# A change to a kernel

A Trainium2 kernel in raw Bass. Each change is traced through the code before it is run; then its result is given, and at the end why.

## The inputs

From the reference program:

~~~python
kernel_name = 'mk_prb_d2_jaxref_r8_a083d4'
~~~

The reference program's inputs, by name, type and shape:

~~~text
L0_attn_hidden_states: float32 [8, 256, 512]
L0_attn_Wqkv: float32 [512, 544]
L0_attn_Wo: float32 [512, 512]
L0_ffn_A: float32 [4, 16, 512]
L0_ffn_B: float32 [4, 512, 16]
L0_ffn_Wr: float32 [4, 512]
L1_attn_Wq: float32 [512, 16, 32]
L1_attn_bq: float32 [16, 32]
L1_attn_Wk: float32 [512, 16, 1]
L1_attn_bk: float32 [16, 1]
L1_attn_Wv: float32 [512, 16, 1]
L1_attn_bv: float32 [16, 1]
L1_ffn_gate_wq: int32 [1792, 512]
L1_ffn_gate_scale: float32 [1792]
L1_ffn_up_wq: int32 [1792, 512]
L1_ffn_up_scale: float32 [1792]
L1_ffn_down_wq: int32 [512, 1792]
L1_ffn_down_scale: float32 [512]
~~~

## The kernel

This version passes the check below. Parts that the changes do not touch are left out, as marked.

~~~python
import math
from contextlib import ExitStack
import numpy as np
import concourse.bass as bass
from concourse import mybir
P = 128
BATCH, SEQ, HID = 8, 256, 512
NH, HD = 32, 16
CHUNK = 512
NCH = BATCH * SEQ // CHUNK
NT = CHUNK // P
NK = HID // P
NB = CHUNK // SEQ
HG = 4
NHG = NH // HG
NE, LR = 4, 16
INTER = 1792
NI = INTER // P
EPS = 1e-5
SCALE = HD ** -0.5
LORA_SCALE = 16.0 / math.sqrt(16.0)
PART_Q = [0, 0, 1, 0, 2, 1]
PART_K = [0, 1, 0, 2, 0, 1]
R_ALIBI = 6 * HD
R_MAX = R_ALIBI + 6
ROWS = R_MAX + 3
TOKC = 2 * HD + NE + NE * LR
C_V, C_L, C_M = HD, 2 * HD, 2 * HD + NE
C1 = 3 * HD
VC = 3 * HD + 1
XS = 256.0
HS = 2.0 ** -17
TR = 4
NJ = SEQ // TR
JT = P // TR
XSLOTS = 6
PSLOTS = 6
F32, BF16, F16, I32 = mybir.dt.float32, mybir.dt.bfloat16, mybir.dt.float16, mybir.dt.int32
ALU = mybir.AluOpType
ACT = mybir.ActivationFunctionType
AX = mybir.AxisListType
def max_groups():
    out, j = [], 0
    while j < NJ:
        n = 8
        while j + n > NJ or n * TR * (j + n) > 512:
            n -= 1
        out.append((j, n))
        j += n
    return out
N_FFN = 2 * NK + 4
MAXG = max_groups()
NMG = len(MAXG)
COST = {"xT0": 1.05, "tok": 1.8, "kT": 0.25, "q": 3.5, "pv": 0.65, "attT": 0.5, "out": 4.4, "xT1": 0.95, "tok1": 1.15,
        "gate": 1.75, "up": 1.75, "half": 3.05, "down": 3.05}
def cost(step):
    if step[0] == "exp":
        return 0.22 if step[3] == 1 else 0.44
    if step[0] == "max":
        j0, count = MAXG[step[2]]
        return 0.06 + count * max(0.085, TR * (j0 + count) / 2400 + 0.015)
    return COST.get(step[0], 0.0)
def item(step, due=None, after=None, gap=0.0):
    return step, due, after, gap
class Order:
    def __init__(self):
        self.now, self.end, self.steps = 0.0, {}, []
    def put(self, step):
        start = self.now
        self.now += cost(step)
        self.end[step] = self.now
        self.steps.append((self.now, step))
    def ready(self, it):
        step, due, after, gap = it
        if after is None:
            return 0.0
        return self.end[after] + gap if after in self.end else math.inf
    def merge(self, timed, filler, ahead):
        timed, filler = [list(t) for t in timed], [list(f) for f in filler]
        open_half = None
        while any(timed) or any(filler):
            heads = [t for t in timed if t and (self.ready(t[0]) <= self.now)
                     and not (open_half and t[0][0][0] in ("xT1", "tok1"))]
            heads.sort(key=lambda t: t[0][1])
            fill = [f for f in filler if f and self.ready(f[0]) <= self.now
                    and not (open_half and f[0][0][0] in B_STEPS and f[0][0] != open_half)]
            if heads and heads[0][0][1] <= self.now:
                track = heads[0]
            elif fill:
                track = fill[0]
            elif heads and heads[0][0][1] <= self.now + ahead:
                track = heads[0]
            else:
                waits = [max(self.ready(t[0]), t[0][1] - ahead) for t in timed if t] + [self.ready(f[0]) for f in filler if f]
                assert min(waits) < math.inf, [t[0] for t in timed + filler if t]
                self.now = min(w for w in waits if w > self.now)
                continue
            step = track.pop(0)[0]
            self.put(step)
            if step[0] == "half":
                open_half = ("down",) + step[1:]
            if step == open_half:
                open_half = None
B_STEPS = ("xT1", "tok1", "gate", "up", "half", "down")
KEPT = 3
LAST = 2 * NCH - 1
def attention_track(i, t0, slot, tail=None):
# ... lines 108 to 118 left out
    return out
def max_track(i, t0, t1):
    first = ("gather", i)
    total = sum(cost(("max", i, n)) for n in range(NMG))
    out, spent = [], 0.0
    for n in range(NMG):
        out += [item(("max", i, n), t0 + (t1 - t0) * spent / total, first if n == 0 else None, 12.0 if i > 1 else 0.0)]
        spent += cost(("max", i, n))
    return out + [item(("nm", i), t1)]
def query_track(c, t0, t1):
    steps = [(("x_load", c), ("mix", c - 1), 0.0)] + [(("ln0", c, t), ("x_load", c) if t == 0 else None, 2.5) for t in range(NT)]
    steps += [(("xn0", c, t), ("ln0", c, t), 2.0) for t in range(NT)]
    steps += [(("xT0", c, t), ("xn0", c, t), 1.2) for t in range(NT)]
    steps += [(("tok", c, 0), ("xT0", c, 1), 0.8), (("q", c, 0), ("xT0", c, 3), 0.8), (("tok", c, 1), None, 0.0),
              (("q", c, 1), None, 0.0), (("kT", c), ("tok", c, 1), 3.0), (("q", c, 2), None, 0.0), (("q", c, 3), None, 0.0)]
    total = sum(cost(s[0]) for s in steps)
    out, spent = [], 0.0
    for step, after, gap in steps:
        out.append(item(step, t0 + (t1 - t0) * spent / total, after, gap))
        spent += cost(step)
    return out
def tail_items(i):
    c, t0 = i // 2, 2 * (i % 2)
    out = [item(("attT", i, 0), None, ("pv", i, NHG - 1), 1.8), item(("attT", i, 1)), item(("attT", i, 2)),
           item(("out", i, 0), None, ("attT", i, 2), 0.9), item(("ln1", c, t0)), item(("out", i, 1)),
           item(("ln1", c, t0 + 1))]
    return out
def norm_items(i):
    c, t0 = i // 2, 2 * (i % 2)
    blocked = ("up", c - 1, NI - 1)
    out = []
    for t in (t0, t0 + 1):
        out += [item(("xn1", c, t), None, blocked if (c and t == 0) else ("ln1", c, t), 0.0 if c and t == 0 else 2.0)]
    out += [item(("xT1", c, t), None, ("xn1", c, t), 1.2) for t in (t0, t0 + 1)]
    return out + [item(("tok1", c, i % 2), None, ("xT1", c, t0 + 1), 2.0)]
def gate_up(c):
    out = []
    for n in range(NI):
        out += [item(("gate", c, n), None, ("xT1", c, 3) if n == 0 else None, 2.0), item(("up", c, n))]
        if n in (1, 2, 3, 4):
            out += [item(("att%d" % n, c))]
    return out
def down(c):
    out = []
    for t in range(NT):
        out += [item(("half", c, t), None, ("up", c, NI - 1) if t == 0 else None, 0.0), item(("down", c, t))]
    return out
def at_due(items, t0, t1):
    total = sum(cost(it[0]) for it in items) + 0.01
    out, spent = [], 0.0
    for step, due, after, gap in items:
        out.append(item(step, t0 + (t1 - t0) * spent / total, after, gap))
        spent += cost(step)
    return out
def schedule():
    o = Order()
    for s in [("start",), ("x_load", 0), ("consts",)]:
        o.put(s)
    o.now = 8.0
    for t in range(NT):
        o.put(("ln0", 0, t))
        o.now += 0.9
        if t:
            o.put(("xn0", 0, t - 1))
            o.now += 0.7
    o.put(("xn0", 0, NT - 1))
    o.put(("tables",))
    for s in [("xT0", 0, t) for t in range(NT)]:
        o.put(s)
    o.now += 1.0
    for s in [("tok", 0, 0), ("q", 0, 0), ("tok", 0, 1), ("q", 0, 1), ("mix", 0), ("kT", 0),
              ("q", 0, 2), ("store", 2), ("q", 0, 3), ("store", 3), ("gather", 0)]:
        o.put(s)
    t = o.now
    o.merge([max_track(0, t + 12.0, t + 26.0), query_track(1, t + 14.0, t + 34.0)[1:],
             [item(("x_load", 1), t), item(("gather", 1), t + 1.0)]], [], 0.0)
    for c in range(NCH):
        t = o.now
        timed = []
        kept = down(c - 2)[-KEPT:] if c >= 2 else []
        chain = []
        load = [item(("x1_load", c, 0)), item(("x1_load", c, 1))]
        late = ([item(("x1_load", c, 2), None, ("down", c - 1, 0), 4.0), item(("x1_load", c, 3), None, ("down", c - 1, 1), 4.0)] if c else
                [item(("x1_load", c, 2)), item(("x1_load", c, 3))])
        if c:
            tail = tail_items(2 * c - 1)
            load[0] = item(load[0][0], None, kept[-1][0] if kept else None)
            chain += tail[:3] + [item(("mix", c))] + tail[3:] + norm_items(2 * c - 1) + load + gate_up(c - 1) + down(c - 1)[:-KEPT] + late
        else:
            chain += [item(("late_loads",), t + 1.0)] + [item(("ffn_load", n), t + 10.0 + 4.0 * n) for n in range(N_FFN)]
            timed_loads = [item(s[0], t + 20.0) for s in load + late] + [item(("setup",), t + 50.0)]
        query = query_track(c + 1, 0, 1) if c and c + 1 < NCH else []
        total = sum(cost(it[0]) for it in chain + kept + query)
        total += sum(cost(("exp", 0, 0, w)) for w in range(3)) * 2 * NHG + 2 * NHG * cost(("pv", 0, 0))
        total += sum(cost(("max", 0, n)) for n in range(NMG)) * (2 if c + 1 < NCH else 1)
        total += sum(cost(it[0]) for it in tail_items(0) + norm_items(0))
        total = max(total, 2 * NHG * 4.6)
        slot = total / (2 * NHG)
        half = total / 2
        timed += [attention_track(2 * c, t, slot) + attention_track(2 * c + 1, t + half, slot)]
        for b in range(NB):
            if 2 * c + b < LAST:
                timed += [max_track(2 * c + b + 1, t + half * b + 13.0, t + half * (b + 1) - 7.0)]
        if query:
            timed += [query_track(c + 1, t + 0.12 * total, t + 0.45 * total)]
        timed += [at_due(tail_items(2 * c), t + half + 0.7 * slot, t + half + 2.5 * slot)
                  + at_due(norm_items(2 * c), t + total - 3.5 * slot, t + total - 0.5 * slot)]
# ... lines 226 to 235 left out
TIMED = schedule()
STEPS = [step for _, step in TIMED]
LAG = {"ACT": {"store": 5.0, "gather": 5.5, "gate": 0.1, "up": 1.9, "mix": 1.0},
# ... lines 239 to 241 left out
def order_of(engine):
    lag = LAG[engine]
    return [step for _, step in sorted(TIMED, key=lambda ts: ts[0] + lag.get(ts[1][0], 0.0))]
POOL_OF = {"xT0": "A", "tok": "A", "kT": "A", "q": "A", "pv": "A", "attT": "A", "out": "A",
           "xT1": "B", "tok1": "B", "gate": "B", "up": "B", "half": "B", "max": "M", "exp": "E"}
USE = {}
# ... lines 248 to 250 left out
def build(nc, x, wqkv, wo, lora_a, lora_b, wr, wq1, bq1, wk1, bk1, wv1, bv1,
          gate_w, gate_s, up_w, up_s, down_w, down_s, q_rows, k_cols, mask, ident_f, ident_b, tri, out):
    with ExitStack() as ctx:
        def sb(name, shape, dt):
            return ctx.enter_context(nc.sbuf_tensor(name, shape, dt))
        def sem(name):
            return ctx.enter_context(nc.semaphore(name))
        def bank(name):
            return ctx.enter_context(nc.psum_tensor(name, [P, 512], F32))
# ... lines 260 to 281 left out
        xa = sb("xa", [P, NT, HID], F32)
        xT = xa[:, :, :].rearrange("p t (k n) -> p t k n", k=NK)
        st0 = sb("st0", [P, NT, 6], F32)
        mv0 = sb("mv0", [P, NT, 2], F32)
        rs0 = sb("rs0", [P, NT], F32)
# ... lines 287 to 312 left out
        grk = sb("grk", [P, NT, NE], F32)
        x1 = sb("x1", [P, XSLOTS, HID], F32)
        st1 = sb("st1", [P, NT, 6], F32)
        mv1 = sb("mv1", [P, NT, 2], F32)
# ... lines 317 to 323 left out
        o1 = sb("o1", [P, NT, HD], F32)
        hbuf = sb("hbuf", [P, 2, NI, CHUNK], F16)
        S = hbuf[:, 1, NI - 4:NI, :].rearrange("p i n -> p (i n)").bitcast(F32)\
            .rearrange("p (t d e) -> p t d e", t=NT, d=HD)
        ebuf = sb("ebuf", [P, 2, CHUNK], F32)
        hf = sb("hf", [P, 2, CHUNK], F32)
        w48f = ebuf[:, 0, 0:NK * C1].rearrange("p (k n) -> p k n", k=NK)
        sprod = ebuf[:, 1, 0:NI]
        spare = hbuf[:, :, NI - 5, :].bitcast(F32)
        m1 = spare[:, 1, 0:2 * NT * HD].rearrange("p (a t d) -> p a t d", a=2, t=NT)
        den1 = spare[:, 1, 2 * NT * HD:3 * NT * HD].rearrange("p (t d) -> p t d", t=NT)
        ytmp = hf[:, 0, :]
        bq_st = ytmp.rearrange("p (d h) -> p d h", h=NH)
        w48r = hf[:, 1, 0:NK * C1].rearrange("p (k n) -> p k n", k=NK)
        pos_nat = probs[0:3 * NH, 0, 0, 0:SEQ].bitcast(BF16)
        pos_perm = probs[0:3 * NH, 1, 0, 0:SEQ].bitcast(BF16)
        BANKS = {k: [bank(f"{k}_bank0"), bank(f"{k}_bank1")] for k in "ABME"}
        s_x = [sem(f"x_tile{t}_loaded") for t in range(NT)]
        s_id, s_wt, s_wq, s_const = sem("identity_loaded"), sem("wtok_loaded"), sem("wq_loaded"), sem("constants_loaded")
        s_tri, s_wo, s_w1 = sem("tri_loaded"), sem("wo_loaded"), sem("layer1_small_loaded")
        s_qrow, s_posin, s_pos, s_posq = sem("slope_rows"), sem("pos_loaded"), sem("pos_permuted"), sem("pos_rows_placed")
        s_init, s_ffn = sem("pool_constants_set"), sem("ffn_weights_loaded")
        s_tab = sem("mask_tables_ready")
        s_cmax, s_call, s_wprep = sem("scale_product_ready"), sem("scale_maximum_ready"), sem("layer1_operands_ready")
        s_var0, s_eps0, s_rs0, s_xn0 = sem("variance0"), sem("variance0_plus_eps"), sem("rstd0"), sem("xn0_ready")
        s_var1, s_eps1, s_rs1, s_xn1 = sem("variance1"), sem("variance1_plus_eps"), sem("rstd1"), sem("xn1_ready")
        FULL = {k: [sem(f"{k}_bank0_full"), sem(f"{k}_bank1_full")] for k in "ABME"}
        FREE = {k: [sem(f"{k}_bank0_used"), sem(f"{k}_bank1_used")] for k in "ABME"}
        s_qh, s_qm, s_qp = sem("q_high"), sem("q_middle"), sem("q_low")
        s_qd = [sem(f"q_tile{m}_in_dram") for m in range(NK)]
        s_gather = [sem(f"q_batch{b}_gathered") for b in range(NB)]
        s_kc = sem("k_columns_ready")
        s_gd, s_ge, s_gated = sem("gate_differences"), sem("gate_exp"), sem("lora_middle_gated")
        s_norm = sem("attention_normalised")
        s_nmp = sem("max_parts_ready")
        s_nmrow = [sem(f"max_rows_placed{b}") for b in range(NB)]
        s_lo01, s_lo2 = sem("probs_low_by_pool"), sem("probs_low_by_vector")
        s_x1 = [sem(f"x1_slot{n}_loaded") for n in range(XSLOTS)]
        s_xh = sem("xs_high_ready")
        s_o1, s_x1o = sem("attention1_ready"), sem("attention1_added")
        s_sd, s_se, s_att1 = sem("scores1_ready"), sem("scores1_exp"), sem("attention1_done")
        s_sig, s_hh, s_hl = sem("gate_tanh"), sem("h_high_ready"), sem("h_low_ready")
        s_y = sem("y_ready")
        s_out = [sem(f"y_slot{n}_stored") for n in range(XSLOTS)]
        d_v = sem("vector_chain")
        def at_least(eng, s, v):
            if v > 0:
                eng.wait_ge(s, v)
        def psum(*step):
            kind, n = USE[step]
            return BANKS[kind][n % 2]
        def full(*step):
            kind, n = USE[step]
            return FULL[kind][n % 2]
        def free(*step):
            kind, n = USE[step]
            return FREE[kind][n % 2]
        def wait_full(eng, *step):
            kind, n = USE[step]
            eng.wait_ge(FULL[kind][n % 2], n // 2 + 1)
        def wait_free(eng, *step):
            kind, n = USE[step]
            at_least(eng, FREE[kind][n % 2], n // 2)
        def wait_used(eng, *step):
            kind, n = USE[step]
            eng.wait_ge(FREE[kind][n % 2], n // 2 + 1)
        def run(engine, steps):
            for name, *args in order_of(engine):
                if name in steps:
                    steps[name](*args)
        x_v = x.rearrange("(c t p) h -> c p t h", p=P, t=NT)
        out_v = out.rearrange("(c t p) h -> c p t h", p=P, t=NT)
        q_dram = nc.dram_tensor("q_parts", [2, NH * HD, 3, NB, SEQ], BF16).ap()
        block = ctx.enter_context(nc.Block())
        kp = "(k p) n -> p k n"
        layer1_small = [(wq1_st, wq1.rearrange("(k p) d h -> p k d h", p=P)),
                        (bq_st, bq1.partition_broadcast(P)),
                        (bias48[:, HD:2 * HD], bk1.partition_broadcast(P)),
                        (bias48[:, 2 * HD:C1], bv1.partition_broadcast(P)),
                        (w48f[:, :, HD:2 * HD], wk1.rearrange(kp, p=P)),
                        (w48f[:, :, 2 * HD:C1], wv1.rearrange(kp, p=P)),
                        (sg[:, :], gate_s), (su[:, :], up_s), (dsb[:, :], down_s.partition_broadcast(P))]
        N_GATHER = len(PART_Q)
        def store_tile(eng, c, m):
            eng.wait_ge(s_qp, c * NK + m + 1)
            eng.dma_start(q_dram[c % 2, m * P:(m + 1) * P, :, :, :],
                          qs[:, m % 2, :, :].rearrange("p a (b t) -> p a b t", b=NB)).then_inc(s_qd[m], 16)
        def gather_heads(eng, i, tiles, parts, g0):
            c, b = i // 2, i % 2
            for m in tiles:
                eng.wait_ge(s_qd[m], 16 * (c + 1))
            h0, h1 = 8 * tiles[0], 8 * (tiles[-1] + 1)
            for g, part in enumerate(parts, g0):
                eng.dma_start(qq[HD * g:HD * g + HD, b, h0:h1, :],
                              q_dram[c % 2, h0 * HD:h1 * HD, part, b, :].rearrange("(h d) t -> d h t", d=HD))\
                   .then_inc(s_gather[b], 16)
        @block.sync
        def _(sp):
            def x_load(c):
                if c:
                    wait_full(sp, "q", c - 1, NK - 1)
                for t in range(NT):
                    sp.dma_start(xa[:, t, :], x_v[c][:, t, :]).then_inc(s_x[t], 16)
                    if c == 0 and t == 0:
                        sp.dma_start(identf[:, :], ident_f).then_inc(s_id, 16)
            def consts():
                sp.dma_start(kc[:, :, R_ALIBI:ROWS], k_cols).then_inc(s_const, 16)
                sp.dma_start(identb[:, :], ident_b).then_inc(s_const, 16)
                sp.dma_start(maskb[:, :], mask).then_inc(s_const, 16)
                sp.dma_start(pos_nat, q_rows[3:6, :, 0:SEQ].rearrange("a h t -> (a h) t")).then_inc(s_posin, 16)
                for b in range(NB):
                    sp.dma_start(qq[R_ALIBI:R_ALIBI + 3, b, :, :], q_rows[0:3, :, 0:SEQ]).then_inc(s_qrow, 16)
            def tables():
                sp.wait_ge(s_pos, 1)
                for b in range(NB):
                    for a in range(3):
                        sp.dma_start(qq[R_ALIBI + 3 + a:R_ALIBI + 4 + a, b, :, :],
                                     pos_perm[a * NH:(a + 1) * NH, :]).then_inc(s_posq, 16)
            def q(c, m):
                if c or m < 2:
                    store_tile(sp, c, m)
            def gather(i):
                c, b = i // 2, i % 2
                if i == 0:
                    gather_heads(sp, 0, (0, 1), PART_Q, 0)
                    gather_heads(sp, 0, (2, 3), PART_Q[0:3], 0)
                    return
                if c:
                    wait_full(sp, "exp", i - 2, NHG - 1, 2)
                gather_heads(sp, i, (0, 1, 2, 3), PART_Q, 0)
            def late_loads():
                sp.dma_start(wo_sb[:, 0:NK, :], wo.rearrange(kp, p=P)).then_inc(s_wo, 16)
                sp.dma_start(wo_sb[0:NE * LR, NK, :], lora_b).then_inc(s_wo, 16)
                for dst, src in layer1_small:
                    sp.dma_start(dst, src).then_inc(s_w1, 16)
            def nm(i):
                b = i % 2
                sp.wait_ge(s_nmp, i + 1)
                for part in range(3):
                    sp.dma_start(qq[R_MAX + part:R_MAX + part + 1, b, :, :].rearrange("o h (r j) -> o (h r) j", r=TR),
                                 nmp[:, b, part, :]).then_inc(s_nmrow[b], 16)
            def x1_load(c, t):
                T = NT * c + t
                at_least(sp, s_out[T % XSLOTS], 16 * (T // XSLOTS))
                sp.dma_start(x1[:, T % XSLOTS, :], x_v[c][:, t, :]).then_inc(s_x1[T % XSLOTS], 16)
            def down(c, t):
                T = NT * c + t
                sp.wait_ge(s_y, T + 1)
                sp.dma_start(out_v[c][:, t, :], x1[:, T % XSLOTS, :]).then_inc(s_out[T % XSLOTS], 16)
            run("SP", {"x_load": x_load, "consts": consts, "tables": tables, "q": q, "gather": gather,
                       "late_loads": late_loads, "nm": nm, "x1_load": x1_load, "down": down})
            for n in range(XSLOTS):
                sp.wait_ge(s_out[n], 16 * len(range(n, NT * NCH, XSLOTS)))
        @block.gpsimd
        def _(pool):
            def start():
                pool.memset(mhalf[:, :], -0.5).then_inc(s_init, 1)
                pool.memset(vv[:, :, :, 3 * HD:VC], 1.0).then_inc(s_init, 1)
                pool.wait_ge(s_init, 2)
                pool.memset(wo_sb[NE * LR:P, NK, :], 0.0).then_inc(s_init, 1)
                pool.wait_ge(s_init, 3)
                pool.memset(midz[:, :, NE * LR:P], 0.0).then_inc(s_init, 1)
                pool.wait_ge(s_init, 4)
            def ffn_load(n):
                k = n // 2
                if n < 2 * NK:
                    pool.dma_start(wgu[:, n % 2, k, :], (gate_w, up_w)[n % 2][k * P:(k + 1) * P, :]).then_inc(s_ffn, 16)
                else:
                    cols = slice((n - 2 * NK) * INTER, (n - 2 * NK + 1) * INTER)
                    pool.dma_start(wd[:, :, :].rearrange("p i n -> p (i n)")[:, cols], down_w[:, cols]).then_inc(s_ffn, 16)
            def rstd(n, t, s_var, mv, rs, s_eps, s_rs):
                pool.wait_ge(s_var, n + 1)
                pool.tensor_scalar(rs[:, t:t + 1], mv[:, t, 1:2], EPS, None, ALU.add).then_inc(s_eps, 1)
                pool.wait_ge(s_eps, n + 1)
                pool.tensor_tensor(rs[:, t:t + 1], rs[:, t:t + 1], mhalf[:, t:t + 1], ALU.pow).then_inc(s_rs, 1)
            def ln0(c, t):
                rstd(NT * c + t, t, s_var0, mv0, rs0, s_eps0, s_rs0)
            def ln1(c, t):
                rstd(NT * c + t, t, s_var1, mv1, rs1, s_eps1, s_rs1)
            def setup():
                pool.wait_ge(s_cmax, 1)
                pool.partition_all_reduce(cmax[:, 1:2], cmax[:, 0:1], P, bass.bass_isa.ReduceOp.max).then_inc(s_call, 1)
            def q(c, m):
                wait_used(pool, "q", c, m)
                pool.tensor_scalar(qs[:, m % 2, 1, :], rq[:, :], 1.0, None, ALU.mult).then_inc(s_qm, 1)
                pool.wait_ge(s_qm, c * NK + m + 1)
                pool.tensor_tensor(qs[:, m % 2, 2, :], rq[:, :], qs[:, m % 2, 1, :], ALU.subtract).then_inc(s_qp, 1)
            def exp(i, g, w):
                u = 3 * (i * NHG + g) + w
                if w < 2:
                    wait_used(pool, "exp", i, g, w)
                    pool.tensor_tensor(probs[:, u % PSLOTS, 1, :], e32[:, u % 2, :], probs[:, u % PSLOTS, 0, :],
                                       ALU.subtract).then_inc(s_lo01, 1)
            def att4(c):
                pool.wait_ge(s_o1, c + 1)
                for t in range(NT):
                    x1v = x1[:, (NT * c + t) % XSLOTS, :].rearrange("p (d h) -> p d h", h=NH)
                    pool.tensor_tensor(x1v, x1v, o1[:, t, :].unsqueeze(2).broadcast_to([P, HD, NH]),
                                       ALU.add).then_inc(s_x1o, 1)
            def up(c, i):
                pool.wait_ge(s_hh, c * NI + i + 1)
                pool.tensor_tensor(hbuf[:, 1, i, :], hf[:, i % 2, :], hbuf[:, 0, i, :], ALU.subtract).then_inc(s_hl, 1)
            run("POOL", {"start": start, "ffn_load": ffn_load, "ln0": ln0, "ln1": ln1, "setup": setup, "q": q, "exp": exp,
                         "att4": att4, "up": up})
        @block.scalar
        def _(act):
            def start():
                act.dma_start(wtok[:, :, 0:C_L], wqkv[:, HID:HID + 2 * HD].rearrange(kp, p=P)).then_inc(s_wt, 16)
                act.dma_start(wtok[:, :, C_L:C_M], wr.rearrange(kp, p=P)).then_inc(s_wt, 16)
                act.dma_start(wtok[:, :, C_M:TOKC], lora_a.rearrange(kp, p=P)).then_inc(s_wt, 16)
                act.dma_start(wq_sb[:, :, :], wqkv[:, 0:HID].rearrange(kp, p=P)).then_inc(s_wq, 16)
                act.dma_start(tri_sb[:, :, :], tri).then_inc(s_tri, 16)
            def store(m):
                store_tile(act, 0, m)
            def gather(i):
                if i == 0:
                    gather_heads(act, 0, (2, 3), PART_Q[3:6], 3)
            def xT0(c, t):
                wait_full(act, "xT0", c, t)
                act.activation(xa[:, t, :], psum("xT0", c, t)[:, :], ACT.Copy).then_inc(free("xT0", c, t), 1)
            def q(c, m):
                n = c * NK + m
                wait_full(act, "q", c, m)
                if n >= 2:
                    act.wait_ge(s_qd[(m - 2) % NK], 16 * ((n - 2) // NK + 1))
                act.activation(qs[:, m % 2, 0, :].rearrange("p (b r j) -> p b r j", b=NB, r=TR),
                               psum("q", c, m)[:, :].rearrange("p (b j r) -> p b r j", b=NB, r=TR), ACT.Copy,
                               scale=SCALE).then_inc(s_qh, 1)
            def kT(c):
                wait_full(act, "kT", c)
                act.activation(kk[:, c % 2, :], psum("kT", c)[0:ROWS, 0:NT * P // 2].bitcast(BF16), ACT.Copy)\
                   .then_inc(free("kT", c), 1)
            def mix(c):
                act.wait_ge(s_gd, c + 1)
                act.activation(gex[:, :, :], gex[:, :, :], ACT.Exp).then_inc(s_ge, 1)
            def exp(i, g, w):
                n = i * NHG + g
                u = 3 * n + w
                if n and w < 2:
                    act.wait_ge(s_lo01, 2 * n) if w == 0 else act.wait_ge(s_lo2, n)
                elif w == 2:
                    act.wait_ge(s_lo01, 2 * n + 1)
# ... lines 566 to 572 left out
            def attT(i, k):
                wait_full(act, "attT", i, k)
                if i:
                    wait_full(act, "out", i - 1, 1)
                if k < 2:
                    act.activation(attnT[:, 2 * k:2 * k + 2, :].rearrange("p k (t j r) -> p (k t) j r", t=2, r=TR),
                                   psum("attT", i, k)[:, :].rearrange("p (x r j) -> p x j r", x=4, r=TR),
                                   ACT.Copy).then_inc(free("attT", i, k), 1)
                else:
                    act.activation(attnT[:, NK, :], psum("attT", i, k)[:, 0:SEQ], ACT.Copy)\
                       .then_inc(free("attT", i, k), 1)
            def xT1(c, t):
                wait_full(act, "xT1", c, t)
                act.activation(xs[:, t, 0, :, :].rearrange("p k n -> p (k n)"), psum("xT1", c, t)[:, :], ACT.Copy,
                               scale=XS).then_inc(s_xh, 1)
            def att2(c):
                act.wait_ge(s_sd, c + 1)
                act.activation(S[:, :, :, :], S[:, :, :, :], ACT.Exp, scale=SCALE).then_inc(s_se, 1)
            def up(c, i):
                wait_used(act, "up", c, i)
                act.activation(hbuf[:, 0, i, :], hf[:, i % 2, :], ACT.Copy).then_inc(s_hh, 1)
            def gate_(c, i):
                if c == 0 and i == 0:
                    act.wait_ge(s_wprep, 1)
                wait_full(act, "gate", c, i)
                if i >= 2:
                    wait_used(act, "gate", c, i - 2)
                act.activation(ebuf[:, i % 2, :], psum("gate", c, i)[:, :], ACT.Tanh, scale=sgx[:, i:i + 1])\
                   .then_inc(s_sig, 1)
# ... lines 602 to 604 left out
        def _(pe):
            def xT0(c, t):
                if c == 0 and t == 0:
                    pe.wait_ge(s_id, 16)
                pe.wait_ge(s_xn0, NT * c + t + 1)
                wait_free(pe, "xT0", c, t)
                for k in range(NK):
                    mm = pe.transpose(psum("xT0", c, t)[:, k * P:(k + 1) * P], xa[:, t, k * P:(k + 1) * P], identf[:, :])
                mm.then_inc(full("xT0", c, t), 1)
            def tok(c, w):
                if c == 0 and w == 0:
                    pe.wait_ge(s_wt, 48)
                wait_used(pe, "xT0", c, 2 * w + 1)
                wait_used(pe, "xT0", c, 2 * w)
                wait_free(pe, "tok", c, w)
                for t in (0, 1):
                    for k in range(NK):
                        mm = pe.matmul(psum("tok", c, w)[:, t * TOKC:(t + 1) * TOKC], xT[:, 2 * w + t, k, :],
                                       wtok[:, k, :], start=(k == 0), stop=(k == NK - 1))
                mm.then_inc(full("tok", c, w), 1)
            def kT(c):
                pe.wait_ge(s_kc, 2 * c + 2)
                if c == 0:
                    pe.wait_ge(s_const, 48)
                wait_free(pe, "kT", c)
                kb = psum("kT", c)[0:ROWS, 0:NT * P // 2].bitcast(BF16)
                for t in range(NT):
                    mm = pe.transpose(kb[:, t * P:(t + 1) * P], kc[:, t, :], identb[:, :])
                mm.then_inc(full("kT", c), 1)
            def q(c, m):
                if c == 0 and m == 0:
                    pe.wait_ge(s_wq, 16)
                    for t in range(NT):
                        wait_used(pe, "xT0", c, t)
                wait_free(pe, "q", c, m)
                for k in range(NK):
                    mm = pe.matmul(psum("q", c, m)[:, :].rearrange("p (t n) -> p t n", t=NT),
                                   wq_sb[:, k, m * P:(m + 1) * P], xT[:, :, k, :], start=(k == 0), stop=(k == NK - 1))
                mm.then_inc(full("q", c, m), 1)
            def max_(i, n):
# ... lines 645 to 647 left out
                if n == 0:
                    wait_used(pe, "kT", c)
                    pe.wait_ge(s_gather[b], 16 * N_GATHER * (c + 1 if b else c + 2))
                if i == 0 and n == 0:
                    pe.wait_ge(s_tab, 2)
                    pe.wait_ge(s_qrow, 16 * NB)
                    pe.wait_ge(s_posq, 48 * NB)
                wait_free(pe, "max", i, n)
                acc = psum("max", i, n)[:, 0:count * width].rearrange("p (g k) -> p g k", g=count)
                pe.matmul(acc[:, :, TR * j0:width], selb[:, :, :].rearrange("p h r -> p (h r)"),
                          mwin[:, 0:count, 0:TR * count], start=True, stop=False, skip_group_check=True)
                for g in range(count):
                    mm = pe.matmul(acc[:, g, :],
                                   qq[0:R_MAX, b, :, :].rearrange("p h (r j) -> p (h r) j", r=TR)[:, :, j0 + g],
                                   kk[0:R_MAX, c % 2, b * SEQ:b * SEQ + width], start=False, stop=True,
                                   skip_group_check=True)
                mm.then_inc(full("max", i, n), 1)
            def exp(i, g, w):
                c, b = i // 2, i % 2
# ... lines 667 to 709 left out
            def out_(i, t):
                if i == 0 and t == 0:
                    pe.wait_ge(s_wo, 32)
                if t == 0:
                    for k in range(3):
                        wait_used(pe, "attT", i, k)
                wait_free(pe, "out", i, t)
                for k in range(NK + 1):
                    mm = pe.matmul(psum("out", i, t)[:, :], attnT[:, k, t * P:(t + 1) * P], wo_sb[:, k, :],
                                   start=(k == 0), stop=(k == NK))
                mm.then_inc(full("out", i, t), 1)
            def xT1(c, t):
                pe.wait_ge(s_xn1, NT * c + t + 1)
                wait_free(pe, "xT1", c, t)
                for k in range(NK):
                    mm = pe.transpose(psum("xT1", c, t)[:, k * P:(k + 1) * P], xn1[t][:, k * P:(k + 1) * P],
                                      identf[:, :])
                mm.then_inc(full("xT1", c, t), 1)
# ... lines 728 to 741 left out
            def gate_or_up(name, c, i, m):
                wait_free(pe, name, c, i)
                for k in range(NK):
                    for part in (0, 1):
                        mm = pe.matmul(psum(name, c, i)[:, :].rearrange("p (t n) -> p t n", t=NT),
                                       wgu[:, m, k, i * P:(i + 1) * P], xs[:, :, part, k, :],
                                       start=(k == 0 and part == 0), stop=(k == NK - 1 and part == 1))
                mm.then_inc(full(name, c, i), 1)
            def gate_(c, i):
                if i == 0:
                    for t in range(NT):
                        wait_used(pe, "xT1", c, t)
                    if c == 0:
                        pe.wait_ge(s_ffn, 16 * N_FFN)
                gate_or_up("gate", c, i, 0)
            def up(c, i):
                gate_or_up("up", c, i, 1)
            def down_tiles(c, t, tiles):
                for i in tiles:
                    if t == 0:
                        pe.wait_ge(s_hl, c * NI + i + 1)
                    for part in (0, 1):
                        mm = pe.matmul(psum("half", c, t)[:, :], hbuf[:, part, i, t * P:(t + 1) * P], wd[:, i, :],
                                       start=(i == 0 and part == 0), stop=(i == NI - 1 and part == 1))
                return mm
            def half(c, t):
                wait_free(pe, "half", c, t)
                down_tiles(c, t, range(NI // 2))
            def down(c, t):
                down_tiles(c, t, range(NI // 2, NI)).then_inc(full("half", c, t), 1)
            run("PE", {"xT0": xT0, "tok": tok, "kT": kT, "q": q, "max": max_, "exp": exp, "pv": pv, "attT": attT, "out": out_,
                 "xT1": xT1, "tok1": tok1, "gate": gate_, "up": up, "half": half, "down": down})
        @block.vector
        def _(dve):
            linked = [0]
            def link(ins):
                linked[0] += 1
                ins.then_inc(d_v, 1)
                dve.wait_ge(d_v, linked[0])
            def tables():
                dve.wait_ge(s_const, 48)
                dve.tensor_copy(identp[:, :].rearrange("p (r j) -> p r j", r=TR),
                                identb[:, :].rearrange("p (j r) -> p r j", r=TR))
                dve.tensor_reduce(blk[:, :], identb[:, 0:32].rearrange("p (g r) -> p g r", r=TR), AX.X, ALU.add)
                link(dve.tensor_reduce(sel[:, :], identb[:, :].rearrange("p (j r) -> p r j", r=TR), AX.X, ALU.add))
                dve.tensor_copy(selb[:, :, :], sel[:, :].unsqueeze(1).broadcast_to([P, NH, TR])).then_inc(s_tab, 1)
                dve.tensor_tensor(mwin[:, :, :], maskb[:, 0:32].unsqueeze(1).broadcast_to([P, 8, 32]),
                                  blk[:, :].unsqueeze(2).broadcast_to([P, 8, 32]), ALU.mult).then_inc(s_tab, 1)
                dve.wait_ge(s_posin, 16)
                dve.tensor_copy(pos_perm.rearrange("p (r j) -> p r j", r=TR),
                                pos_nat.rearrange("p (j r) -> p r j", r=TR)).then_inc(s_pos, 1)
            def stats(t, n, xin, st, mv, s_var):
                link(dve.bn_stats(st[:, t, :], xin))
                dve.bn_aggr(mv[:, t, :], st[:, t, :]).then_inc(s_var, 1)
            def ln0(c, t):
                dve.wait_ge(s_x[t], 16 * (c + 1))
                stats(t, NT * c + t, xa[:, t, :], st0, mv0, s_var0)
            def xn0(c, t):
                dve.wait_ge(s_rs0, NT * c + t + 1)
                dve.tensor_scalar(xa[:, t, :], xa[:, t, :], mv0[:, t, 0:1], rs0[:, t:t + 1],
                                  ALU.subtract, ALU.mult).then_inc(s_xn0, 1)
            def ln1(c, t):
                wait_used(dve, "out", 2 * c + t // 2, t % 2)
                stats(t, NT * c + t, x1[:, (NT * c + t) % XSLOTS, :], st1, mv1, s_var1)
            def xn1_(c, t):
                dve.wait_ge(s_rs1, NT * c + t + 1)
                if c and t == 0:
                    wait_full(dve, "up", c - 1, NI - 1)
                dve.tensor_scalar(xn1[t], x1[:, (NT * c + t) % XSLOTS, :], mv1[:, t, 0:1], rs1[:, t:t + 1],
                                  ALU.subtract, ALU.mult).then_inc(s_xn1, 1)
            def tok(c, w):
                if c == 0 and w == 0:
                    dve.wait_ge(s_const, 48)
                    dve.wait_ge(s_init, 4)
                if c and w == 0:
                    wait_full(dve, "kT", c - 1)
                    dve.wait_ge(s_gated, c)
                ts = slice(2 * w, 2 * w + 2)
                tk = psum("tok", c, w)[:, 0:2 * TOKC].rearrange("p (t n) -> p t n", t=2)
                vc = vv[:, c % 2, ts, :]
                wait_full(dve, "tok", c, w)
                dve.tensor_copy(lm[:, ts, :], tk[:, :, C_L:TOKC])
                link(dve.tensor_copy(vc[:, :, 0:HD], tk[:, :, C_V:C_L]))
# ... lines 825 to 829 left out
                dve.tensor_tensor(kres[:, ts, :], tk[:, :, 0:HD], kg[:, :, 0, :],
                                  ALU.subtract).then_inc(free("tok", c, w), 1)
                wait_used(dve, "tok", c, w)
                link(dve.tensor_copy(kg[:, :, 1:6:4, :], kres[:, ts, :].unsqueeze(2).broadcast_to([P, 2, 2, HD])))
                dve.tensor_tensor(kg[:, :, 3, :], kres[:, ts, :], kg[:, :, 1, :], ALU.subtract).then_inc(s_kc, 1)
            def q(c, m):
                dve.wait_ge(s_qh, c * NK + m + 1)
                at_least(dve, s_qp, c * NK + m)
                for b in range(NB):
                    cols = slice(b * SEQ, (b + 1) * SEQ)
                    sub = dve.scalar_tensor_tensor(out=rq[:, cols].rearrange("p (r j) -> p r j", r=TR),
                                                   in0=psum("q", c, m)[:, cols].rearrange("p (j r) -> p r j", r=TR),
                                                   scalar=SCALE,
                                                   in1=qs[:, m % 2, 0, cols].rearrange("p (r j) -> p r j", r=TR),
                                                   op0=ALU.mult, op1=ALU.subtract)
                sub.then_inc(free("q", c, m), 1)
            def mix(c):
                lg = lm[:, :, 0:NE]
                dve.wait_ge(s_kc, 2 * c + 2)
# ... lines 849 to 875 left out
            def setup():
                dve.wait_ge(s_w1, 16 * len(layer1_small))
                link(dve.tensor_tensor(sprod[:, :], sg[:, :], su[:, :], ALU.mult))
                link(dve.scalar_tensor_tensor(out=sprod[:, :], in0=sprod[:, :], scalar=-1.0, in1=sprod[:, :],
                                              op0=ALU.mult, op1=ALU.max))
                dve.tensor_reduce(cmax[:, 0:1], sprod[:, :], AX.X, ALU.max).then_inc(s_cmax, 1)
                link(dve.tensor_reduce(w48f[:, :, 0:HD], wq1_st, AX.X, ALU.add))
                link(dve.tensor_reduce(bias48[:, 0:HD], bq_st, AX.X, ALU.add))
# ... lines 884 to 895 left out
            def max_(i, n):
                j0, count = MAXG[n]
                width = TR * (j0 + count)
                wait_full(dve, "max", i, n)
                dve.tensor_reduce(mx[:, i % 2, j0:j0 + count],
                                  psum("max", i, n)[:, 0:count * width].rearrange("p (g k) -> p g k", g=count), AX.X,
                                  ALU.max).then_inc(free("max", i, n), 1)
            def nm(i):
                c, b = i // 2, i % 2
                for n in (NMG - 2, NMG - 1):
                    wait_used(dve, "max", i, n)
                at_least(dve, s_nmrow[b], 48 * c)
                mv = mx[:, b, :]
                link(dve.tensor_scalar(nmp[:, b, 0, :], mv, -1.0, None, ALU.mult))
                link(dve.scalar_tensor_tensor(out=nres[:, :], in0=mv, scalar=-1.0, in1=nmp[:, b, 0, :],
                                              op0=ALU.mult, op1=ALU.subtract))
                link(dve.tensor_copy(nmp[:, b, 1, :], nres[:, :]))
                dve.tensor_tensor(nmp[:, b, 2, :], nres[:, :], nmp[:, b, 1, :], ALU.subtract).then_inc(s_nmp, 1)
            def exp(i, g, w):
                if w < 2:
                    return
                n = i * NHG + g
                u = 3 * n + 2
                wait_used(dve, "exp", i, g, 2)
                dve.tensor_tensor(probs[:, u % PSLOTS, 1, :], e32[:, u % 2, :], probs[:, u % PSLOTS, 0, :],
                                  ALU.subtract).then_inc(s_lo2, 1)
# ... lines 922 to 938 left out
            def out_(i, t):
                T = 2 * i + t
                dve.wait_ge(s_x1[T % XSLOTS], 16 * (T // XSLOTS + 1))
                wait_full(dve, "out", i, t)
                dve.tensor_tensor(x1[:, T % XSLOTS, :], psum("out", i, t)[:, :], x1[:, T % XSLOTS, :],
                                  ALU.add).then_inc(free("out", i, t), 1)
            def xT1(c, t):
                dve.wait_ge(s_xh, NT * c + t + 1)
                dve.scalar_tensor_tensor(out=xs[:, t, 1, :, :].rearrange("p k n -> p (k n)"),
                                         in0=psum("xT1", c, t)[:, :], scalar=XS,
                                         in1=xs[:, t, 0, :, :].rearrange("p k n -> p (k n)"), op0=ALU.mult,
                                         op1=ALU.subtract).then_inc(free("xT1", c, t), 1)
            def tok1(c, w):
                wait_full(dve, "tok1", c, w)
                dve.tensor_reduce(t48[:, 2 * w:2 * w + 2, :],
                                  psum("tok1", c, w)[:, 0:6 * C1].rearrange("p (t a n) -> p t n a", t=2, a=3),
                                  AX.X, ALU.add).then_inc(free("tok1", c, w), 1)
                if w == 1:
                    wait_used(dve, "tok1", c, 0)
                    wait_used(dve, "tok1", c, 1)
                    link(dve.scalar_tensor_tensor(out=t48[:, :, :], in0=t48[:, :, :], scalar=1.0 / XS,
                                                  in1=bias48[:, :].unsqueeze(1).broadcast_to([P, NT, C1]),
                                                  op0=ALU.mult, op1=ALU.add))
            def att1(c):
                q, k = t48[:, :, 0:HD], t48[:, :, HD:2 * HD]
                whole = [P, NT, HD, HD]
                s4 = S[:, :, :, :]
                dve.tensor_reduce(kext[:, 0, :], k, AX.X, ALU.max)
                link(dve.tensor_reduce(kext[:, 1, :], k, AX.X, ALU.min))
                dve.tensor_tensor(m1[:, 0, :, :], q, kext[:, 0, :].unsqueeze(2).broadcast_to([P, NT, HD]), ALU.mult)
                link(dve.tensor_tensor(m1[:, 1, :, :], q, kext[:, 1, :].unsqueeze(2).broadcast_to([P, NT, HD]),
                                       ALU.mult))
                dve.tensor_tensor(m1[:, 0, :, :], m1[:, 0, :, :], m1[:, 1, :, :], ALU.max)
                link(dve.tensor_tensor(s4, q.unsqueeze(3).broadcast_to(whole), k.unsqueeze(2).broadcast_to(whole),
                                       ALU.mult))
            def att2(c):
                whole = [P, NT, HD, HD]
                s4 = S[:, :, :, :]
                dve.tensor_tensor(s4, s4, m1[:, 0, :, :].unsqueeze(3).broadcast_to(whole), ALU.subtract)\
                   .then_inc(s_sd, 1)
            def att3(c):
                v = t48[:, :, 2 * HD:C1]
                s4 = S[:, :, :, :]
                dve.wait_ge(s_se, c + 1)
                link(dve.tensor_reduce(den1[:, :, :], s4, AX.X, ALU.add))
                link(dve.tensor_tensor(s4, s4, v.unsqueeze(2).broadcast_to([P, NT, HD, HD]), ALU.mult))
            def att4(c):
                dve.tensor_reduce(o1[:, :, :], S[:, :, :, :], AX.X, ALU.add).then_inc(s_att1, 1)
                link(dve.reciprocal(den1[:, :, :], den1[:, :, :]))
                dve.wait_ge(s_att1, c + 1)
                dve.tensor_tensor(o1[:, :, :], o1[:, :, :], den1[:, :, :], ALU.mult).then_inc(s_o1, 1)
            def gate_(c, i):
                dve.wait_ge(s_sig, c * NI + i + 1)
                if i >= 2:
                    dve.wait_ge(s_hl, c * NI + i - 1)
                dve.scalar_tensor_tensor(out=hf[:, i % 2, :], in0=ebuf[:, i % 2, :], scalar=1.0,
                                         in1=psum("gate", c, i)[:, :], op0=ALU.add,
                                         op1=ALU.mult).then_inc(free("gate", c, i), 1)
            def up(c, i):
                wait_used(dve, "gate", c, i)
                wait_full(dve, "up", c, i)
                dve.scalar_tensor_tensor(out=hf[:, i % 2, :], in0=psum("up", c, i)[:, :], scalar=sux[:, i:i + 1],
                                         in1=hf[:, i % 2, :], op0=ALU.mult, op1=ALU.mult)\
                   .then_inc(free("up", c, i), 1)
            def down(c, t):
                T = NT * c + t
                wait_full(dve, "half", c, t)
                if t == 0:
                    dve.wait_ge(s_hl, (c + 1) * NI)
                dve.wait_ge(s_x1o, T + 1)
                at_least(dve, s_y, T)
                dve.tensor_tensor(ytmp, psum("half", c, t)[:, :], dsb[:, :], ALU.mult).then_inc(free("half", c, t), 1)
                wait_used(dve, "half", c, t)
                dve.tensor_tensor(x1[:, T % XSLOTS, :], x1[:, T % XSLOTS, :], ytmp, ALU.add).then_inc(s_y, 1)
            run("DVE", {"tables": tables, "ln0": ln0, "xn0": xn0, "ln1": ln1, "xn1": xn1_, "tok": tok, "q": q, "mix": mix,
                        "setup": setup, "max": max_, "nm": nm, "exp": exp, "pv": pv, "out": out_, "xT1": xT1, "tok1": tok1,
                        "att1": att1, "att2": att2, "att3": att3, "att4": att4, "gate": gate_, "up": up, "down": down})
def _parts(a, n=3):
    out, rest = [], np.asarray(a, np.float64)
    for _ in range(n):
        p = rest.astype(np.dtype("bfloat16"))
        out.append(p)
        rest = rest - p.astype(np.float64)
    return np.stack(out)
def _constants():
# ... lines 1024 to 1029 left out
    q_rows[3:6] = np.tile(_parts(-slopes[:, None] * pos[None, :]), (1, 1, NB))
# ... lines 1031 to 1034 left out
    return {
# ... lines 1036 to 1039 left out
        "tri": np.tile(np.tril(np.ones((NE, NE), np.float32), -1)[None], (P, 1, 1)),
    }
def kernel(**inputs):
# ... lines 1043 to 1062 left out
    for name, v in laid.items():
        v = np.ascontiguousarray(v)
        arrays[f"in_{name}"] = v
        args.append(nc.dram_tensor(f"in_{name}", v.shape, mybir.dt.from_np(v.dtype), kind="ExternalInput").ap())
    args.append(nc.dram_tensor("out_y", (BATCH * SEQ, HID), F32, kind="ExternalOutput").ap())
# ... lines 1068 to 1071 left out
~~~

## The check

Each version is built for the chip and then run in the instruction-level simulator with its race detector on. The run must end, and the outputs must be finite and agree with the reference within bounds. A version can fail by a data race, a semaphore race, a deadlock, NaN or inf, wrong values, a read of memory that it has not written, or a refusal by the build. The simulator fills memory that was never written with NaN and refuses most reads of bytes that still belong to an earlier tile.

## Change 1, to the kernel above

~~~diff
--- before.py
+++ after.py
@@ -172,7 +172,7 @@
     return out
 def schedule():
     o = Order()
-    for s in [("start",), ("x_load", 0), ("consts",)]:
+    for s in [("start",), ("x_load", 0), ("consts",), ("x_load", 1)]:
         o.put(s)
     o.now = 8.0
     for t in range(NT):
@@ -186,12 +186,14 @@
     for s in [("xT0", 0, t) for t in range(NT)]:
         o.put(s)
     o.now += 1.0
-    for s in [("tok", 0, 0), ("q", 0, 0), ("tok", 0, 1), ("q", 0, 1), ("mix", 0), ("kT", 0),
-              ("q", 0, 2), ("store", 2), ("q", 0, 3), ("store", 3), ("gather", 0)]:
+    for s in [("tok", 0, 0), ("q", 0, 0), ("tok", 0, 1), ("q", 0, 1), ("kT", 0),
+              ("q", 0, 2), ("store", 2), ("q", 0, 3), ("store", 3), ("gather", 0), ("gather", 1)]:
         o.put(s)
     t = o.now
-    o.merge([max_track(0, t + 12.0, t + 26.0), query_track(1, t + 14.0, t + 34.0)[1:],
-             [item(("x_load", 1), t), item(("gather", 1), t + 1.0)]], [], 0.0)
+    o.put(("mix", 0))
+    query = query_track(1, t + 0.1, t + 26.0)[1:]
+    query[0] = item(query[0][0], t)
+    o.merge([max_track(0, t + 11.0, t + 23.0), query], [], 0.0)
     for c in range(NCH):
         t = o.now
         timed = []
@@ -391,6 +393,8 @@
             for name, *args in order_of(engine):
                 if name in steps:
                     steps[name](*args)
+        def x_in(c, t):
+            return x1[:, t, :] if c == 1 else xa[:, t, :]
         x_v = x.rearrange("(c t p) h -> c p t h", p=P, t=NT)
         out_v = out.rearrange("(c t p) h -> c p t h", p=P, t=NT)
         q_dram = nc.dram_tensor("q_parts", [2, NH * HD, 3, NB, SEQ], BF16).ap()
@@ -420,10 +424,10 @@
         @block.sync
         def _(sp):
             def x_load(c):
-                if c:
+                if c > 1:
                     wait_full(sp, "q", c - 1, NK - 1)
                 for t in range(NT):
-                    sp.dma_start(xa[:, t, :], x_v[c][:, t, :]).then_inc(s_x[t], 16)
+                    sp.dma_start(x_in(c, t), x_v[c][:, t, :]).then_inc(s_x[t], 16)
                     if c == 0 and t == 0:
                         sp.dma_start(identf[:, :], ident_f).then_inc(s_id, 16)
             def consts():
@@ -464,6 +468,8 @@
                                  nmp[:, b, part, :]).then_inc(s_nmrow[b], 16)
             def x1_load(c, t):
                 T = NT * c + t
+                if c == 0:
+                    sp.wait_ge(s_xn0, NT + t + 1)
                 at_least(sp, s_out[T % XSLOTS], 16 * (T // XSLOTS))
                 sp.dma_start(x1[:, T % XSLOTS, :], x_v[c][:, t, :]).then_inc(s_x1[T % XSLOTS], 16)
             def down(c, t):
@@ -795,10 +801,12 @@
                 dve.bn_aggr(mv[:, t, :], st[:, t, :]).then_inc(s_var, 1)
             def ln0(c, t):
                 dve.wait_ge(s_x[t], 16 * (c + 1))
-                stats(t, NT * c + t, xa[:, t, :], st0, mv0, s_var0)
+                stats(t, NT * c + t, x_in(c, t), st0, mv0, s_var0)
             def xn0(c, t):
                 dve.wait_ge(s_rs0, NT * c + t + 1)
-                dve.tensor_scalar(xa[:, t, :], xa[:, t, :], mv0[:, t, 0:1], rs0[:, t:t + 1],
+                if c == 1 and t == 0:
+                    wait_full(dve, "q", 0, NK - 1)
+                dve.tensor_scalar(xa[:, t, :], x_in(c, t), mv0[:, t, 0:1], rs0[:, t:t + 1],
                                   ALU.subtract, ALU.mult).then_inc(s_xn0, 1)
             def ln1(c, t):
                 wait_used(dve, "out", 2 * c + t // 2, t % 2)
~~~

### Trace

1. The diff, hunk by hunk.
   - `schedule()` head: step `("x_load", 1)` joins `start`, `x_load 0`, `consts`.
   - `schedule()` body: `mix 0` moves behind both gathers, `gather 1` follows `gather 0`, and the chunk 1 query track starts earlier, its first item due at `t` with no predecessor.
   - `x_in(c, t)`: a new name, `x1[:, t, :]` for c = 1, else `xa[:, t, :]`.
   - `x_load` on SP: the wait on q full applies only for c > 1; the destination is `x_in`; the increment is still on `s_x[t]`.
   - `x1_load`: for c = 0, a new wait `s_xn0 >= NT + t + 1`.
   - `ln0` and `xn0` on DVE: they read `x_in`; `xn0(1, 0)` gains `wait_full(dve, "q", 0, NK - 1)`.

2. New name and shapes. `x1` is `[P, 6, HID]` F32, so slots 0 to 3 exist and each view is [128, 512] F32, the same as a tile of `xa`. The DMA in and the bn_stats and tensor_scalar reads of SBUF are legal. Chunk 1 bytes of slot t are written by `x_load(1)` under the same expression `x_in(1, t)` before `ln0(1, t)` reads them, which waits for `s_x[t] >= 32`. That is the full total of both DMAs, so this read is covered.

3. Is the old content of `xa` still needed when `xn0(1, t)` writes it? Readers are the PE matmuls `tok(0, w)` and `q(0, m)`, through `xT`. `xn0(1, 0)` waits for the full increment on the last matmul of `q(0, 3)`. The Trainium skill states that matmuls start and complete in program order, and `tok(0, 0)`, `tok(0, 1)`, `q(0, 0..2)` are scheduled ahead of `q(0, 3)`. The writes for t = 1, 2, 3 stand behind that wait on DVE. Covered.

4. Is `x1` slot t overwritten by `x1_load(0, t)` before chunk 1 has read it? The wait is `s_xn0 >= 4 + t + 1`: 5, 6, 7, 8. Counts 1 to 4 come from chunk 0, and count 5 + t from `xn0(1, t)`, the last reader of that slot; `ln0(1, t)` precedes it on DVE through `s_var0`, `s_eps0`, `s_rs0`. The `sp.wait_ge(s_xn0, NT + t + 1)` line closes this.

5. Statistics buffers. `ln0(1, t)` overwrites `mv0[:, t]`, last read by `xn0(0, t)`. Formerly the load itself came after q full. Now DVE has passed `wait_full(dve, "tok", 0, w)` for w = 0, 1 before `ln0(1, 0)`; PE `tok` waits for ACT's use of `xT0` for all four tiles, and those transposes waited on `s_xn0`. So all four `xn0(0, t)` have finished. `rs0` is rewritten by Pool only after the new variance, hence later still.

6. Semaphore `s_x[t]`. The SP lines are:
   - `x_load(0)`: `sp.dma_start(x_in(0, t), ...).then_inc(s_x[t], 16)` for t = 0..3;
   - `x_load(1)`: the same with `x1[:, t, :]`, again on `s_x[t]`.

   The first reader is `dve.wait_ge(s_x[t], 16 * (c + 1))`, which for c = 0 is 16. Can increments of `x_load(1)` reach it? `start`, `x_load` and `consts` have cost 0.0 in `COST.get(step[0], 0.0)`, so `x_load 0`, `consts` and `x_load 1` all carry time 0.0. The SP lag table is left out, but a lag depends on the step name only, so both loads get the same key. Steps named `x_load` therefore have equal keys, and the stable sort leaves between them at most steps of that same key.

7. What may stand between them on SP? `consts` has only `dma_start` lines, with no wait. `tables` is scheduled after 8.0 plus several gaps, and `q`, `gather` later. An odd lag could only bring a step in between by hitting the equal key exactly. The printed lines thus give the queue: 4 tiles of chunk 0 with `identf`, the `consts` DMAs, 4 tiles of chunk 1, with no SP wait between. The old guard `if c: wait_full(sp, "q", c - 1, NK - 1)` used to supply it, since q(0, 3) full follows `ln0(0, t)` through xn0, xT0 and PE. With `if c > 1` it is gone for c = 1.

8. Does the queue order save the count? A DMA is split over up to 16 SDMA engines, each posting its own +1. The Trainium skill warns that two DMAs in flight on one semaphore break a wait at the first total, because the later one's early completions fill the count, and that completion is not FIFO per issuing engine. By hand for t = 0: suppose 15 engines have finished chunk 0's tile 0 and one has not. The count is 15; an engine that is ahead finishes its share of chunk 1's tile 0, and the count is 16. DVE passes `wait_ge(s_x[0], 16)` and `bn_stats` reads `xa[:, 0, :]` while the last engine's 8 partitions are still being written. The wait at 16 can be met by different increments.

9. Could the different destination buffer matter? It removes the overwrite of `xa`, but not the shared count. Nothing on SP or DVE orders the second increment after the wait at 16: `ln0(0, t)` is DVE work and SP waits for none of it before `x_load(1)`. The same holds for t = 1, 2, 3. For c = 2, `x_load(2)` does wait for `q(1, 3)` full, so the wait at 32 is unaffected.

10. Do neighbouring semaphores show the same pattern elsewhere? `s_w1`, `s_wt`, `s_const`, `s_qrow` and `s_posq` are awaited at their whole totals. `s_x1[n]` is reused only after `s_out[n]`, and `s_nmrow` only after `at_least(dve, s_nmrow[b], 48 * c)`. So `s_x` at 16 is the one wait at a partial total with a further DMA in flight.

11. Moved `gather 1` and `mix 0`. `gather(1)` waits for `s_qd[m] >= 16`, all four stored before `gather 0` could end its waits on SP; it writes `qq` b = 1, with its own `s_gather[1]`, awaited at 96. ACT's `mix` has key t + 1.0, while `xT0(1, 0)` comes at least 3.2 after t before its own lag, so DVE's `mix(0)` should get its exponent before chunk 1 reaches ACT. `store(2)` and `store(3)` have keys at most t + 5.0; `q(1, 0)`, which waits on `s_qd[2]`, follows four transposes and `tok`, so it is later. No cycle appears; the bodies of `mix` and parts of `LAG` are left out.

12. Weighing. The `xa` and `x1` reuse is covered by the added waits. The uncovered fault is `s_x[t]`: chunk 0's wait at 16 while both 16-increments are in flight. It is met at the start, at `ln0(0, 0)`, on every schedule the printed steps allow. The early read of `xa` that could follow is a consequence of it. The forecast is a semaphore race on `s_x`. What remains open is whether the detector treats two DMAs of one queue as ordered.

Verdict before the run: it fails with a semaphore race (chance of passing: 13 in 100).

### Result

The version failed with a semaphore race.

~~~text
SemaphoreRace: SP (I-63) increments semaphore 100:x_tile0_loaded from 16 to 32 and is not ordered after DVE (I-7818)'s wait for it >= 16, which can be met by SP (I-52) (incremented it to 16) and also by this update: on hardware the wait may pass after either.
~~~

## Trying a fix

Step 8 found this fault: SP I-63 is `x_load(1)` raising `x_tile0_loaded` from 16 to 32, I-52 is `x_load(0)`, and DVE I-7818 is the wait in `ln0(0, 0)`. A separate semaphore per early tile, with later `s_x` totals lowered by 16, keeps the early load.

~~~diff
--- before.py
+++ after.py
@@ -342,4 +342,5 @@
         BANKS = {k: [bank(f"{k}_bank0"), bank(f"{k}_bank1")] for k in "ABME"}
         s_x = [sem(f"x_tile{t}_loaded") for t in range(NT)]
+        s_xe = [sem(f"x_early_tile{t}_loaded") for t in range(NT)]
         s_id, s_wt, s_wq, s_const = sem("identity_loaded"), sem("wtok_loaded"), sem("wq_loaded"), sem("constants_loaded")
         s_tri, s_wo, s_w1 = sem("tri_loaded"), sem("wo_loaded"), sem("layer1_small_loaded")
@@ -428,5 +429,5 @@
                     wait_full(sp, "q", c - 1, NK - 1)
                 for t in range(NT):
-                    sp.dma_start(x_in(c, t), x_v[c][:, t, :]).then_inc(s_x[t], 16)
+                    sp.dma_start(x_in(c, t), x_v[c][:, t, :]).then_inc((s_xe if c == 1 else s_x)[t], 16)
                     if c == 0 and t == 0:
                         sp.dma_start(identf[:, :], ident_f).then_inc(s_id, 16)
@@ -801,5 +802,5 @@
                 dve.bn_aggr(mv[:, t, :], st[:, t, :]).then_inc(s_var, 1)
             def ln0(c, t):
-                dve.wait_ge(s_x[t], 16 * (c + 1))
+                dve.wait_ge((s_xe if c == 1 else s_x)[t], 16 * max(1, c))
                 stats(t, NT * c + t, x_in(c, t), st0, mv0, s_var0)
             def xn0(c, t):
~~~

Each `s_xe[t]` receives one increment of 16 and is awaited at 16. On `s_x[t]`, chunks 0, 2 and 3 reach 16, 32 and 48, and chunks 2 and 3 load only after the preceding q is full. Four more semaphores should fit. The remaining risk is a second fault in the moved `mix` or the early `gather 1`, whose surroundings are partly left out; the printed waits make that less likely. Chance of passing: 85 in 100.

The patched version passed the check.

The run confirms that with chunk 1's tiles on `s_xe` no race, deadlock or wrong value remains, so `mix` and `gather 1`, the remaining risk in the forecast, are sound under this check; the patched version was not run on a chip. The patch cures the fault: it adds no wait, keeps the early load and gives up only four semaphores.

## Why change 1 failed

The deciding rule is the Trainium skill's, in its DMA notes: a DMA's 16 is the sum of completions of separate engines, so a wait for one transfer's count needs a semaphore that no other transfer in flight together with it raises; transfers awaited together at their whole total may share one.

A chip can be harmed: `bn_stats` may read part of `xa[:, t, :]` before it lands. The same notes report stale partitions on trn2 from this pattern; this kernel was not run on a chip.

The trace in hindsight. The cause is the one the trace reached. Steps 6 to 9 decided it. Recounted: the waits `s_xn0` 5 to 8, the gather total 96 for b = 1, `s_posq` 96, and `s_qd[2]` at 16 for `q(1, 0)` all agree with the code. The result settles the doubt left in step 12: two DMAs of one SP queue are not taken as ordered for the count. Steps 6 and 7 used an unseen SP lag table but argued around it; step 5 took DVE's order of `tok` before `ln0(1, 0)` without the full `LAG`, and step 11 leaned on the partly printed `LAG` and the unseen `mix` body. The patched version keeps the buffer waits of steps 3 and 4 unchanged.

To carry over. When a prefetch drops the wait in front of a DMA and sends its data to another buffer, check the completion semaphore as well as the bytes: a wait at the first DMA's total is unsound if the second DMA on that semaphore can be in flight before the first has completed.
